# A change to a kernel

A Trainium2 kernel in Tile for eight cores. Each change is traced through the code before it is run; then its result is given, and at the end why.

## The inputs

From the reference program:

~~~python
kernel_name = 'mk_adj_resnorm_d4_adj_r2_82d9f9'
~~~

The reference program's inputs, by name, type and shape, before any split over the cores:

~~~text
x: bfloat16 [4096, 64]
adj: bfloat16 [4096, 4096]
L0_gnn_weight: bfloat16 [64, 64]
L0_gnn_bias: bfloat16 [64]
L1_gnn_W1: bfloat16 [64, 64]
L1_gnn_wih1: bfloat16 [192, 64]
L1_gnn_whh1: bfloat16 [192, 64]
L1_gnn_bih1: bfloat16 [192]
L1_gnn_bhh1: bfloat16 [192]
L1_gnn_W2: bfloat16 [64, 64]
L1_gnn_wih2: bfloat16 [192, 64]
L1_gnn_whh2: bfloat16 [192, 64]
L1_gnn_bih2: bfloat16 [192]
L1_gnn_bhh2: bfloat16 [192]
L2_gnn_W: bfloat16 [64, 64]
L3_gnn_W: bfloat16 [64, 128]
~~~

## The kernel

This version passes the check below.

~~~python
import ml_dtypes
import numpy as np
import concourse.bass as bass
import concourse.tile as tile
from concourse import mybir
DT = mybir.dt
ALU = mybir.AluOpType
AF = mybir.ActivationFunctionType
AX = mybir.AxisListType
ET = mybir.EngineType
NB = 8
CUT = 100.0
EPS = 1e-5
def input_shard_spec():
    return {"adj": (("core_a", "core_b", "hbm"), None)}
def kernel(tc, ins, outs):
    nc = tc.nc
    bf, f32, i16 = DT.bfloat16, DT.float32, DT.int16
    x, adj = ins["x"], ins["adj"]
    out = outs[0]
    pe = nc.tensor
    eye = np.eye(128, dtype=np.float32)
    tri = np.zeros((128, 128), dtype=np.float32)
    for p in range(128):
        tri[p, :p] = -128.0
    cen = np.kron(np.eye(2), np.eye(64) - 1.0 / 64.0).astype(np.float32)
    sel = np.zeros((128, 512), dtype=np.float32)
    for row, slot in ((0, 0), (1, 1), (2, 2), (3, 0), (4, 1), (5, 3)):
        sel[row, 128 * slot : 128 * slot + 128] = 1.0
    consts_np = np.concatenate(
        [eye, tri, np.full((128, 128), -128.0, np.float32), -128.0 * eye, cen, sel], axis=1
    ).astype(ml_dtypes.bfloat16)
    consts_d = nc.inline_tensor(consts_np, name="consts_np")
    with (
        tc.sbuf_pool(name="big", bufs=1) as big,
        tc.sbuf_pool(name="l0", bufs=5) as l0,
        tc.sbuf_pool(name="l0g", bufs=8) as l0g,
        tc.sbuf_pool(name="lw", bufs=2) as lw,
        tc.psum_pool(name="ps", bufs=1) as psp,
    ):
        banks = [psp.tile([128, 512], f32, name=f"bank{i}") for i in range(8)]
        consts = big.tile([128, 1152], bf, name="consts")
        ident = consts[:, 0:128]
        triw = consts[:, 128:256]
        onesw = consts[:, 256:384]
        m128 = consts[:, 384:512]
        cenw = consts[:, 512:640]
        selw = consts[:, 640:1152]
        nc.scalar.preload_act_table(AF.Abs_reciprocal_sqrt)
        xall = big.tile([128, NB, 256], bf, name="xall")
        adjr = [big.tile([128, 4, 512], bf, name=f"adjr{a}") for a in range(NB)]
        adjv = adj[:, :].rearrange("(p q) c -> p q c", q=4)
        sync_order = tc.manual_schedule(engines={ET.SP})
        sync_order.__enter__()
        nc.sync.dma_start(out=consts[:, 0:512], in_=consts_d[:, 0:512])
        def load_adj(a):
            nc.sync.dma_start(out=adjr[a][:], in_=adjv[:, :, 512 * a : 512 * a + 512])
        load_adj(7)
        load_adj(6)
        nc.sync.dma_start(out=consts[:, 512:1152], in_=consts_d[:, 512:1152])
        nc.sync.dma_start(out=xall[:], in_=x[:, :].rearrange("(a p t) f -> p a (t f)", a=NB, p=128))
        load_adj(5)
        xown = big.tile([128, 4, 64], bf, name="xown")
        pid = nc.gpsimd.partition_id()
        nc.gpsimd.dma_start(
            out=xown[:], in_=x[bass.ds(pid * 512, 512), :].rearrange("(p t) f -> p t f", t=4)
        )
        zt = big.tile([128, 512], bf, name="zt")
        nc.vector.memset(zt[:], 0.0)
        ones64 = big.tile([128, 64], bf, name="ones64")
        nc.vector.memset(ones64[:], 1.0)
        epst = big.tile([128, 1], f32, name="epst")
        nc.vector.memset(epst[:], EPS)
        gath = [[big.tile([128, NB, 128], bf, name=f"gath{k}{c}") for c in range(2)] for k in range(5)]
        adjT = [big.tile([128, 4, 512], bf, name=f"adjT{a}") for a in range(NB)]
        def bd_load(name, n, src):
            t = big.tile([128, n, 128], bf, name=name)
            nc.gpsimd.memset(t[:], 0.0)
            for h in range(2):
                s = slice(64 * h, 64 * h + 64)
                nc.sync.dma_start(out=t[s, :, s], in_=src)
            return t
        one = lambda w: w[:, :].unsqueeze(1)
        w0 = bd_load("w0", 1, one(ins["L0_gnn_weight"]))
        w2 = bd_load("w2", 1, one(ins["L2_gnn_W"]))
        load_adj(4)
        w3 = bd_load("w3", 2, ins["L3_gnn_W"][:, :].rearrange("o (s f) -> o s f", s=2))
        b0 = big.tile([128, 1], f32, name="b0")
        b0r = big.tile([128, 1], bf, name="b0r")
        for h in range(2):
            nc.sync.dma_start(
                out=b0r[64 * h : 64 * h + 64, :], in_=ins["L0_gnn_bias"][:].rearrange("(f o) -> f o", o=1)
            )
        nc.gpsimd.tensor_copy(b0[:], b0r[:])
        load_adj(3)
        gru_in = []
        for k in (1, 2):
            wih = bd_load(f"wih{k}", 3, ins[f"L1_gnn_wih{k}"][:, :].rearrange("(g o) f -> o g f", g=3))
            whh = bd_load(f"whh{k}", 3, ins[f"L1_gnn_whh{k}"][:, :].rearrange("(g o) f -> o g f", g=3))
            load_adj(4 - 2 * k)
            wd = bd_load(f"W{k}", 1, one(ins[f"L1_gnn_W{k}"]))
            bt = big.tile([128, 2, 64], bf, name=f"bt{k}")
            nc.gpsimd.memset(bt[:], 0.0)
            for i, nm in ((0, "bih"), (3, "bhh")):
                for h in range(2):
                    nc.sync.dma_start(
                        out=bt[i : i + 3, h, :], in_=ins[f"L1_gnn_{nm}{k}"][:].rearrange("(g f) -> g f", g=3)
                    )
            if k == 1:
                load_adj(1)
            gru_in.append((wd, wih, whh, bt))
        sync_order.__exit__(None, None, None)
        def bview(i, n):
            return banks[i][:].bitcast(bf)[:, 0:n]
        def mm(o, lhsT, rhs, start, stop):
            pe.matmul(o, lhsT=lhsT, rhs=rhs, start=start, stop=stop, skip_group_check=True)
        w02T = big.tile([128, 256], bf, name="w02T")
        w02c = big.tile([128, 256], bf, name="w02c")
        w0c, w2c = w02c[:, 0:128], w02c[:, 128:256]
        w3c = big.tile([128, 2, 128], bf, name="w3c")
        gru = []
        prep = []
        def prep_a():
            ps = bview(7, 256)
            pe.transpose(ps[:, 0:128], w0[:, 0, :], ident)
            pe.transpose(ps[:, 128:256], w2[:, 0, :], ident)
            nc.vector.tensor_copy(w02T[:], ps)
        def prep_b():
            ps = banks[7][:, 0:256]
            mm(ps[:, 0:128], w02T[:, 0:128], cenw, True, True)
            mm(ps[:, 128:256], w02T[:, 128:256], cenw, True, True)
            nc.vector.tensor_copy(w02c[:], ps)
        def prep_c():
            ps = banks[7][:, 0:256]
            mm(ps[:, 0:128], w3[:, 0, :], cenw, True, True)
            mm(ps[:, 128:256], w3[:, 1, :], cenw, True, True)
            nc.vector.tensor_tensor(w3c[:, 0, :], ps[:, 0:128], cenw, op=ALU.add)
            nc.vector.tensor_copy(w3c[:, 1, :], ps[:, 128:256])
        prep += [prep_a, prep_b, prep_c]
        for k in range(2):
            wd, wih, whh, bt = gru_in[k]
            wihT = big.tile([128, 384], bf, name=f"wihT{k}")
            wh = big.tile([128, 3, 128], bf, name=f"wh{k}")
            WT = big.tile([128, 128], bf, name=f"WT{k}")
            wi = big.tile([128, 3, 128], bf, name=f"wi{k}")
            gru.append((wi, wh, bt))
            def p1(wih=wih, wihT=wihT):
                ps = bview(7, 384)
                for g in range(3):
                    pe.transpose(ps[:, 128 * g : 128 * g + 128], wih[:, g, :], ident)
                nc.vector.tensor_copy(wihT[:], ps)
            def p2(whh=whh, wh=wh):
                ps = bview(7, 384)
                for g in range(3):
                    pe.transpose(ps[:, 128 * g : 128 * g + 128], whh[:, g, :], ident)
                nc.scalar.copy(wh[:].rearrange("p g o -> p (g o)"), ps)
            def p3(wd=wd, WT=WT):
                ps = bview(7, 128)
                pe.transpose(ps, wd[:, 0, :], ident)
                nc.vector.tensor_copy(WT[:], ps)
            def p4(WT=WT, wihT=wihT, wi=wi):
                ps = banks[7][:, 0:384]
                mm(ps, WT[:], wihT[:], True, True)
                nc.scalar.copy(wi[:].rearrange("p g o -> p (g o)"), ps)
            prep += [p1, p2, p3, p4]
        vl0 = l0.tile([128, 512], bf, name="vl")
        nc.gpsimd.memset(vl0[:], 0.0)
        nc.gpsimd.memset(vl0[0:1, :], -CUT)
        vl = {0: vl0}
        M, S2, V, W, G = {}, {}, {}, {}, {}
        agg0 = banks[5][:, 0:256]
        def tr(k, t):
            a = NB - 1 - k
            i = (2 * k + t // 2) % 3
            if t == 0:
                M[k] = l0.tile([128, 4, 512], bf, name="m")
                S2[k] = l0.tile([128, 2, 512], bf, name="s2")
                V[k] = l0.tile([128, 512], bf, name="v")
                W[k] = l0.tile([128, 4, 512], i16, name="w")
            pt = bview(i, 1024).rearrange("p (t n) -> p t n", t=2)
            for q in range(4):
                o = 256 * (q % 2) + 128 * (q // 2)
                pe.transpose(pt[:, t % 2, o : o + 128], adjr[a][:, q, t::4], ident)
            if t % 2 == 1:
                dst = adjT[a][:, t - 1 : t + 1, :]
                if t == 3 and k % 2 == 0:
                    nc.vector.tensor_copy(dst, pt)
                else:
                    nc.scalar.copy(dst, pt)
        def mask(k, tp):
            a = NB - 1 - k
            m = M[k]
            nc.vector.tensor_scalar(
                m[:, 2 * tp : 2 * tp + 2, :], adjT[a][:, 2 * tp : 2 * tp + 2, :], 0.0, None, op0=ALU.not_equal
            )
            nc.vector.tensor_tensor(S2[k][:, tp, :], m[:, 2 * tp, :], m[:, 2 * tp + 1, :], op=ALU.add)
            if tp == 1:
                eng = nc.vector if k in (0, NB - 1) else nc.gpsimd
                eng.tensor_tensor(V[k][:], S2[k][:, 0, :], S2[k][:, 1, :], op=ALU.add)
                if k < NB - 1:
                    vl[k + 1] = l0.tile([128, 512], bf, name="vl")
                    nc.gpsimd.tensor_tensor(vl[k + 1][:], vl[k][:], V[k][:], op=ALU.add)
        def chain(k, t, bank, base):
            ch = banks[bank][:]
            if base:
                mm(ch, onesw, vl[k][:], True, False)
                mm(ch, triw, V[k][:], False, True)
                if t == 1:
                    mm(ch, m128, S2[k][:, 1, :], False, True)
            else:
                mm(ch, m128, M[k][:, t + 1, :], False, True)
            if t != 0:
                G[k, t] = l0g.tile([128, 512], i16, name="g")
                nc.scalar.activation(G[k, t][:], ch, AF.Relu)
        def gate(k, t, bank):
            if t != 0:
                nc.vector.tensor_tensor(
                    W[k][:, t, :].bitcast(bf), G[k, t][:].bitcast(bf), M[k][:, t, :], op=ALU.mult
                )
            else:
                nc.vector.scalar_tensor_tensor(
                    W[k][:, t, :], banks[bank][:], 0.0, M[k][:, t, :], op0=ALU.max, op1=ALU.mult
                )
        def agg(k):
            a = NB - 1 - k
            for t in reversed(range(4)):
                for h in range(2):
                    mm(
                        agg0[64 * h : 64 * h + 64, :], xall[:, a, 64 * t : 64 * t + 64],
                        W[k][:, t, 256 * h : 256 * h + 256].bitcast(bf),
                        k == 0 and t == 3, k == NB - 1 and t == 0,
                    )
        CH = (3, 4, 6)
        order = {ET.PE, ET.Activation, ET.DVE}
        with tc.manual_schedule(engines=order):
            for _ in range(5):
                mm(banks[7][:], zt[:, 0:128], zt[:], True, True)
            for t in range(4):
                tr(0, t)
            mask(0, 0)
            mask(0, 1)
            for t in range(4):
                tr(1, t)
            mask(1, 0)
            steps = {}
            for k in range(6):
                for i in range(4):
                    steps[4 * k + 3 * i] = [(k, 3 - i, CH[k % 3], i == 0)]
            b6, b7 = (3, 1), (4, 2)
            for u, st in (
                (24, [(6, 3, b6[0], True)]),
                (25, [(6, 1, b6[1], True)]),
                (27, [(6, 2, b6[0], False)]),
                (28, [(6, 0, b6[1], False), (7, 3, b7[0], True)]),
                (29, [(7, 1, b7[1], True)]),
                (30, [(7, 2, b7[0], False)]),
                (31, [(7, 0, b7[1], False)]),
            ):
                steps[u] = steps.get(u, []) + st
            late = {u: [] for u in range(40)}
            for u, st in steps.items():
                for k, t, bank, base in st:
                    late[u + (1 if t == 0 or u >= 24 else 2)].append((k, t, bank))
            aggs = {4 * k + 12: k for k in range(5)} | {31: 5, 32: 6, 33: 7}
            for u in range(34):
                for st in steps.get(u, []):
                    chain(*st)
                for st in late[u]:
                    gate(*st)
                if u in aggs:
                    agg(aggs[u])
                kk, t = u // 4 + 2, u % 4
                if kk < NB:
                    tr(kk, t)
                if t == 0 and kk - 1 < NB:
                    mask(kk - 1, 1)
                if t == 3 and kk < NB:
                    mask(kk, 0)
                if u >= 19 and prep:
                    prep.pop(0)()
        PN, TF, GT, AG = (4, 6), (4, 6), (2, 3), (0, 1)
        DPS = 7
        cs = [slice(0, 128), slice(128, 256)]
        with (
            tc.collective(
                replica_groups=[list(range(8))], shared_outs=[g[:] for gg in gath for g in gg], sems=10
            ) as cc,
            tc.manual_schedule(engines={ET.PE}),
        ):
            pairs = [(a, t) for a in range(NB) for t in range(4)]
            left = list(pairs)
            def fill(n):
                for _ in range(n):
                    if left:
                        a, t = left.pop(0)
                        for h in range(2):
                            mm(
                                banks[DPS][64 * h : 64 * h + 64, 0:256], ones64[:],
                                adjT[a][:, t, 256 * h : 256 * h + 256], (a, t) == (0, 0), not left,
                            )
                    else:
                        mm(banks[5][:, 0:256], zt[:, 0:128], zt[:, 0:256], True, True)
            def pn(c):
                return banks[PN[c]][:, 0:128]
            def tf(c, i=0):
                return banks[TF[c]][:].bitcast(bf)[:, 512 + 128 * i : 640 + 128 * i]
            def gt(c, i):
                return banks[GT[c]][:, 128 * i : 128 * i + 128]
            def ag(c):
                return banks[AG[c]][:, 0:128]
            def to_feat(node, c, dst, i=0, eng=None):
                pe.transpose(tf(c, i), node, ident)
                nc.scalar.copy(dst, tf(c, i))
            def layer_norm(c, outs_):
                ss = lw.tile([128, 2], f32, name=f"ss{c}")
                for h in range(2):
                    sq = lw.tile([128, 64], bf, name=f"sq{c}{h}")
                    v = pn(c)[:, 64 * h : 64 * h + 64]
                    nc.scalar.activation(sq[:], v, AF.Square, accum_out=ss[:, h : h + 1])
                rs = lw.tile([128, 2], f32, name=f"rs{c}")
                nc.scalar.activation(rs[:], ss[:], AF.Abs_reciprocal_sqrt, bias=epst[:], scale=1.0 / 64.0)
                pv = pn(c).rearrange("p (h f) -> p h f", h=2)
                for o, ex in outs_:
                    sc = rs
                    if ex is not None:
                        sc = lw.tile([128, 2], f32, name=f"rse{c}")
                        nc.vector.tensor_tensor(sc[:], rs[:], ex, op=ALU.mult)
                    nc.vector.tensor_tensor(
                        o.rearrange("p (h f) -> p h f", h=2), pv,
                        sc[:].unsqueeze(2).to_broadcast([128, 2, 64]), op=ALU.mult,
                    )
            def send(k, c, payload):
                cc.remote_dma_broadcast_einops(
                    gath[k][c][:], payload, remote_sem=cc.sems[2 * k + c], repeat="R p f -> S p R f"
                )
            def recv(k):
                for c in range(2):
                    cc.wait_inc(cc.sems[2 * k + c], 16, acquire=[gath[k][c][:]])
            def spmm(k, p, c, start, stop, part=range(NB)):
                for a in part:
                    for t in range(2):
                        for h in range(2):
                            mm(
                                ag(c)[64 * h : 64 * h + 64, :], gath[k][p][:, a, 64 * t : 64 * t + 64],
                                adjT[a][:, 2 * p + t, 256 * h + 128 * c : 256 * h + 128 * c + 128],
                                start and (a, t) == (0, 0), stop and (a, t) == (NB - 1, 1),
                            )
            def node(name):
                return big.tile([128, 2, 128], bf, name=name)
            def feat(name):
                return big.tile([128, 256], bf, name=name)
            xoT = feat("xoT")
            xown2 = xown[:].rearrange("p (c h) f -> p c (h f)", c=2)
            for c in range(2):
                pe.transpose(tf(c), xown2[:, c, :], ident)
                nc.vector.tensor_scalar(xoT[:, cs[c]], tf(c), b0[:], None, op0=ALU.add)
            agg0s = feat("agg0s")
            for c in range(2):
                (nc.scalar.mul if c else nc.vector.tensor_scalar_mul)(
                    agg0s[:, cs[c]], agg0[:, cs[c]], float(2.0 ** (127 - CUT))
                )
            x1, x1T = node("x1"), feat("x1T")
            for c in range(2):
                mm(pn(c), xoT[:, cs[c]], cenw, True, False)
                mm(pn(c), agg0s[:, cs[c]], w0c, False, True)
            for c in range(2):
                layer_norm(c, [(x1[:, c, :], None)])
                send(0, c, x1[:, c, :])
            recv(0)
            fill(6)
            for c in range(2):
                to_feat(x1[:, c, :], c, x1T[:, cs[c]])
            def gru_pre(k, c, hT):
                wi, wh, bt = gru[k]
                mm(banks[GT[c]][:], bt[:].rearrange("o h f -> o (h f)"), selw, True, False)
                for i in (0, 1, 3):
                    mm(gt(c, i), wh[:, min(i, 2), :], hT[:, cs[c]], False, i == 3)
            def evac(c):
                ags = lw.tile([128, 128], bf, name=f"ags{c}")
                nc.vector.tensor_copy(ags[:], ag(c))
                return ags
            def gru_post(k, c, hT, ags):
                wi, wh, bt = gru[k]
                for i in (0, 2, 1):
                    mm(gt(c, i), wi[:, i, :], ags[:], False, True)
                r = lw.tile([128, 128], f32, name=f"r{c}")
                nc.scalar.activation(r[:], gt(c, 0), AF.Sigmoid)
                z = lw.tile([128, 128], bf, name=f"z{c}")
                nc.scalar.activation(z[:], gt(c, 1), AF.Sigmoid)
                omz = lw.tile([128, 128], bf, name=f"omz{c}")
                nc.scalar.activation(omz[:], gt(c, 1), AF.Sigmoid, scale=-1.0)
                t1 = lw.tile([128, 128], f32, name=f"t1{c}")
                nc.vector.tensor_tensor(t1[:], r[:], gt(c, 3), op=ALU.mult)
                t2 = lw.tile([128, 128], f32, name=f"t2{c}")
                nc.vector.tensor_tensor(t2[:], t1[:], gt(c, 2), op=ALU.add)
                zx = lw.tile([128, 128], bf, name=f"zx{c}")
                nc.vector.tensor_tensor(zx[:], z[:], hT[:, cs[c]], op=ALU.mult)
                n = lw.tile([128, 128], bf, name=f"n{c}")
                nc.scalar.activation(n[:], t2[:], AF.Tanh)
                t3 = lw.tile([128, 128], bf, name=f"t3{c}")
                nc.vector.tensor_tensor(t3[:], omz[:], n[:], op=ALU.mult)
                return t3, zx
            for c in range(2):
                gru_pre(0, c, x1T)
            fill(4)
            for c in range(2):
                spmm(0, 0, c, True, False)
            spmm(0, 1, 0, False, True)
            ags = evac(0)
            spmm(0, 1, 1, False, False, range(0, 5))
            tz = [gru_post(0, 0, x1T, ags)]
            spmm(0, 1, 1, False, True, range(5, NB))
            tz.append(gru_post(0, 1, x1T, evac(1)))
            fill(4)
            h1, h1T = node("h1"), feat("h1T")
            for c in range(2):
                t3, zx = tz[c]
                mm(pn(c), zx[:], ident, True, False)
                mm(pn(c), t3[:], ident, False, True)
                nc.vector.tensor_scalar(h1[:, c, :], pn(c), 0.0, None, op0=ALU.max)
                send(1, c, h1[:, c, :])
                fill(4)
            recv(1)
            for c in range(2):
                to_feat(h1[:, c, :], c, h1T[:, cs[c]])
            for c in range(2):
                gru_pre(1, c, h1T)
            fill(len(left))
            deg = big.tile([128, 256], f32, name="deg")
            rdeg = big.tile([128, 256], f32, name="rdeg")
            dcl = big.tile([128, 256], f32, name="dcl")
            dsq = big.tile([128, 256], f32, name="dsq")
            dinv = big.tile([128, 256], f32, name="dinv")
            dinvb = big.tile([128, 256], bf, name="dinvb")
            nc.vector.tensor_scalar(deg[:], banks[DPS][:, 0:256], 1.0, None, op0=ALU.add)
            for c in range(2):
                nc.vector.reciprocal(rdeg[:, cs[c]], deg[:, cs[c]])
            nc.vector.tensor_scalar(dcl[:], deg[:], 1e-35, None, op0=ALU.max)
            nc.scalar.activation(dsq[:], dcl[:], AF.Abs_reciprocal_sqrt)
            nc.vector.scalar_tensor_tensor(dinv[:], deg[:], 0.0, dsq[:], op0=ALU.is_gt, op1=ALU.mult)
            nc.vector.tensor_copy(dinvb[:], dinv[:])
            dnode = big.tile([128, 2, 2], f32, name="dnode")
            for c in range(2):
                spmm(1, 0, c, True, False)
            spmm(1, 1, 0, False, True)
            for c in range(2):
                pe.transpose(tf(c, 1), dinvb[:, cs[c]], ident)
                nc.vector.tensor_copy(dnode[:, c, :], tf(c, 1).rearrange("p (h f) -> p h f", h=2)[:, :, 0])
            ags = evac(0)
            spmm(1, 1, 1, False, False, range(0, 5))
            tz = [gru_post(1, 0, h1T, ags)]
            spmm(1, 1, 1, False, True, range(5, NB))
            tz.append(gru_post(1, 1, h1T, evac(1)))
            x2, y2, x2T, y2T = node("x2"), node("y2"), feat("x2T"), feat("y2T")
            for c in range(2):
                mm(pn(c), x1T[:, cs[c]], cenw, True, False)
            fill(4)
            for c in range(2):
                t3, zx = tz[c]
                hp = lw.tile([128, 128], bf, name=f"hp{c}")
                nc.vector.tensor_tensor(hp[:], t3[:], zx[:], op=ALU.add)
                hr = lw.tile([128, 128], bf, name=f"hr{c}")
                nc.vector.tensor_scalar(hr[:], hp[:], 0.0, None, op0=ALU.max)
                mm(pn(c), hr[:], cenw, False, True)
                fill(2)
            for c in range(2):
                layer_norm(c, [(y2[:, c, :], dnode[:, c, :]), (x2[:, c, :], None)])
                send(2, c, y2[:, c, :])
            recv(2)
            fill(4)
            for c in range(2):
                to_feat(y2[:, c, :], c, y2T[:, cs[c]])
                to_feat(x2[:, c, :], c, x2T[:, cs[c]], i=1)
            fill(6)
            def tail(k, scale, w):
                for c in range(2):
                    spmm(k, 0, c, k != 2, False)
                a = [lw.tile([128, 128], bf, name=f"ags{c}") for c in range(2)]
                spmm(k, 1, 0, False, True)
                nc.vector.tensor_tensor(a[0][:], ag(0), scale[:, cs[0]], op=ALU.mult)
                spmm(k, 1, 1, False, False, range(0, 5))
                mm(pn(0), a[0][:], w, False, True)
                spmm(k, 1, 1, False, True, range(5, NB))
                nc.vector.tensor_tensor(a[1][:], ag(1), scale[:, cs[1]], op=ALU.mult)
                fill(2)
                mm(pn(1), a[1][:], w, False, True)
                fill(6)
            for c in range(2):
                mm(ag(c), ident, y2T[:, cs[c]], True, False)
                mm(pn(c), x2T[:, cs[c]], cenw, True, False)
            tail(2, dinv, w2c)
            x3, x3T = node("x3"), feat("x3T")
            for c in range(2):
                layer_norm(c, [(x3[:, c, :], None)])
                send(3, c, x3[:, c, :])
            recv(3)
            for c in range(2):
                to_feat(x3[:, c, :], c, x3T[:, cs[c]])
            for c in range(2):
                mm(pn(c), x3T[:, cs[c]], w3c[:, 0, :], True, False)
            fill(8)
            tail(3, rdeg, w3c[:, 1, :])
            x4 = node("x4")
            for c in range(2):
                layer_norm(c, [(x4[:, c, :], None)])
                send(4, c, x4[:, c, :])
            recv(4)
            outv = out[:, :].rearrange("(a p c h) f -> c p a (h f)", a=NB, p=128, c=2)
            for c in range(2):
                (nc.scalar if c else nc.sync).dma_start(out=outv[c], in_=gath[4][c][:])
~~~

## The check

Each version is built for the chip and then run in the instruction-level simulator with its race detector on. The run must end, and the outputs must be finite and agree with the reference within bounds. A version can fail by a data race, a semaphore race, a deadlock, NaN or inf, wrong values, a read of memory that it has not written, or a refusal by the build. The simulator fills memory that was never written with NaN and refuses most reads of bytes that still belong to an earlier tile. Tile gives a tile its slot at its first write; tiles of one tag take their slots in the order in which the code first writes them, while other ready work may be reordered; a deadlock over slots is found when the kernel is built.

## Change 1, to the kernel above

~~~diff
--- before.py
+++ after.py
@@ -33,8 +33,7 @@
     consts_d = nc.inline_tensor(consts_np, name="consts_np")
     with (
         tc.sbuf_pool(name="big", bufs=1) as big,
-        tc.sbuf_pool(name="l0", bufs=5) as l0,
-        tc.sbuf_pool(name="l0g", bufs=8) as l0g,
+        tc.sbuf_pool(name="l0", bufs=4) as l0,
         tc.sbuf_pool(name="lw", bufs=2) as lw,
         tc.psum_pool(name="ps", bufs=1) as psp,
     ):
@@ -52,12 +51,15 @@
         adjv = adj[:, :].rearrange("(p q) c -> p q c", q=4)
         sync_order = tc.manual_schedule(engines={ET.SP})
         sync_order.__enter__()
-        nc.sync.dma_start(out=consts[:, 0:512], in_=consts_d[:, 0:512])
+        nc.sync.dma_start(out=consts[:, 0:128], in_=consts_d[:, 0:128])
         def load_adj(a):
             nc.sync.dma_start(out=adjr[a][:], in_=adjv[:, :, 512 * a : 512 * a + 512])
-        load_adj(7)
+        for i in range(2):
+            nc.sync.dma_start(
+                out=adjr[7][:, 2 * i : 2 * i + 2, :], in_=adjv[:, 2 * i : 2 * i + 2, 3584:4096]
+            )
+        nc.sync.dma_start(out=consts[:, 128:1152], in_=consts_d[:, 128:1152])
         load_adj(6)
-        nc.sync.dma_start(out=consts[:, 512:1152], in_=consts_d[:, 512:1152])
         nc.sync.dma_start(out=xall[:], in_=x[:, :].rearrange("(a p t) f -> p a (t f)", a=NB, p=128))
         load_adj(5)
         xown = big.tile([128, 4, 64], bf, name="xown")
@@ -71,7 +73,9 @@
         nc.vector.memset(ones64[:], 1.0)
         epst = big.tile([128, 1], f32, name="epst")
         nc.vector.memset(epst[:], EPS)
-        gath = [[big.tile([128, NB, 128], bf, name=f"gath{k}{c}") for c in range(2)] for k in range(5)]
+        gath = [[big.tile([128, NB, 128], bf, name=f"gath{k}{c}")[:] for c in range(2)] for k in range(4)]
+        gout = big.tile([128, NB, 256], bf, name="gout")
+        gath.append([gout[:, :, 128 * c : 128 * c + 128] for c in range(2)])
         adjT = [big.tile([128, 4, 512], bf, name=f"adjT{a}") for a in range(NB)]
         def bd_load(name, n, src):
             t = big.tile([128, n, 128], bf, name=name)
@@ -131,7 +135,7 @@
             mm(ps[:, 128:256], w02T[:, 128:256], cenw, True, True)
             nc.vector.tensor_copy(w02c[:], ps)
         def prep_c():
-            ps = banks[7][:, 0:256]
+            ps = banks[5][:, 0:256]
             mm(ps[:, 0:128], w3[:, 0, :], cenw, True, True)
             mm(ps[:, 128:256], w3[:, 1, :], cenw, True, True)
             nc.vector.tensor_tensor(w3c[:, 0, :], ps[:, 0:128], cenw, op=ALU.add)
@@ -145,21 +149,21 @@
             wi = big.tile([128, 3, 128], bf, name=f"wi{k}")
             gru.append((wi, wh, bt))
             def p1(wih=wih, wihT=wihT):
-                ps = bview(7, 384)
+                ps = bview(5, 384)
                 for g in range(3):
                     pe.transpose(ps[:, 128 * g : 128 * g + 128], wih[:, g, :], ident)
                 nc.vector.tensor_copy(wihT[:], ps)
             def p2(whh=whh, wh=wh):
-                ps = bview(7, 384)
+                ps = bview(5, 384)
                 for g in range(3):
                     pe.transpose(ps[:, 128 * g : 128 * g + 128], whh[:, g, :], ident)
                 nc.scalar.copy(wh[:].rearrange("p g o -> p (g o)"), ps)
             def p3(wd=wd, WT=WT):
-                ps = bview(7, 128)
+                ps = bview(5, 128)
                 pe.transpose(ps, wd[:, 0, :], ident)
                 nc.vector.tensor_copy(WT[:], ps)
             def p4(WT=WT, wihT=wihT, wi=wi):
-                ps = banks[7][:, 0:384]
+                ps = banks[5][:, 0:384]
                 mm(ps, WT[:], wihT[:], True, True)
                 nc.scalar.copy(wi[:].rearrange("p g o -> p (g o)"), ps)
             prep += [p1, p2, p3, p4]
@@ -168,6 +172,7 @@
         nc.gpsimd.memset(vl0[0:1, :], -CUT)
         vl = {0: vl0}
         M, S2, V, W, G = {}, {}, {}, {}, {}
+        pts = {}
         agg0 = banks[5][:, 0:256]
         def tr(k, t):
             a = NB - 1 - k
@@ -177,29 +182,30 @@
                 S2[k] = l0.tile([128, 2, 512], bf, name="s2")
                 V[k] = l0.tile([128, 512], bf, name="v")
                 W[k] = l0.tile([128, 4, 512], i16, name="w")
+                G[k] = l0.tile([128, 4, 512], i16, name="g")
             pt = bview(i, 1024).rearrange("p (t n) -> p t n", t=2)
             for q in range(4):
                 o = 256 * (q % 2) + 128 * (q // 2)
                 pe.transpose(pt[:, t % 2, o : o + 128], adjr[a][:, q, t::4], ident)
             if t % 2 == 1:
                 dst = adjT[a][:, t - 1 : t + 1, :]
-                if t == 3 and k % 2 == 0:
+                if k == 0:
+                    nc.vector.tensor_scalar(M[k][:, t - 1 : t + 1, :], pt, 0.0, None, op0=ALU.not_equal)
+                    nc.scalar.copy(dst, pt)
+                elif t == 3:
                     nc.vector.tensor_copy(dst, pt)
                 else:
                     nc.scalar.copy(dst, pt)
-        def mask(k, tp):
-            a = NB - 1 - k
+        def mask(k):
+            nc.vector.tensor_scalar(M[k][:], adjT[NB - 1 - k][:], 0.0, None, op0=ALU.not_equal)
+        def sums(k):
             m = M[k]
-            nc.vector.tensor_scalar(
-                m[:, 2 * tp : 2 * tp + 2, :], adjT[a][:, 2 * tp : 2 * tp + 2, :], 0.0, None, op0=ALU.not_equal
-            )
-            nc.vector.tensor_tensor(S2[k][:, tp, :], m[:, 2 * tp, :], m[:, 2 * tp + 1, :], op=ALU.add)
-            if tp == 1:
-                eng = nc.vector if k in (0, NB - 1) else nc.gpsimd
-                eng.tensor_tensor(V[k][:], S2[k][:, 0, :], S2[k][:, 1, :], op=ALU.add)
-                if k < NB - 1:
-                    vl[k + 1] = l0.tile([128, 512], bf, name="vl")
-                    nc.gpsimd.tensor_tensor(vl[k + 1][:], vl[k][:], V[k][:], op=ALU.add)
+            nc.vector.tensor_tensor(S2[k][:], m[:, 0::2, :], m[:, 1::2, :], op=ALU.add)
+            eng = nc.vector if k in (0, NB - 1) else nc.gpsimd
+            eng.tensor_tensor(V[k][:], S2[k][:, 0, :], S2[k][:, 1, :], op=ALU.add)
+            if k < NB - 1:
+                vl[k + 1] = l0.tile([128, 512], bf, name="vl")
+                nc.gpsimd.tensor_tensor(vl[k + 1][:], vl[k][:], V[k][:], op=ALU.add)
         def chain(k, t, bank, base):
             ch = banks[bank][:]
             if base:
@@ -209,18 +215,12 @@
                     mm(ch, m128, S2[k][:, 1, :], False, True)
             else:
                 mm(ch, m128, M[k][:, t + 1, :], False, True)
-            if t != 0:
-                G[k, t] = l0g.tile([128, 512], i16, name="g")
-                nc.scalar.activation(G[k, t][:], ch, AF.Relu)
-        def gate(k, t, bank):
-            if t != 0:
-                nc.vector.tensor_tensor(
-                    W[k][:, t, :].bitcast(bf), G[k, t][:].bitcast(bf), M[k][:, t, :], op=ALU.mult
-                )
-            else:
-                nc.vector.scalar_tensor_tensor(
-                    W[k][:, t, :], banks[bank][:], 0.0, M[k][:, t, :], op0=ALU.max, op1=ALU.mult
-                )
+            nc.scalar.activation(G[k][:, t, :], ch, AF.Relu)
+        def gate(k, p):
+            sl = slice(2 * p, 2 * p + 2)
+            nc.vector.tensor_tensor(
+                W[k][:, sl, :].bitcast(bf), G[k][:, sl, :].bitcast(bf), M[k][:, sl, :], op=ALU.mult
+            )
         def agg(k):
             a = NB - 1 - k
             for t in reversed(range(4)):
@@ -233,57 +233,65 @@
         CH = (3, 4, 6)
         order = {ET.PE, ET.Activation, ET.DVE}
         with tc.manual_schedule(engines=order):
-            for _ in range(5):
+            for _ in range(7):
                 mm(banks[7][:], zt[:, 0:128], zt[:], True, True)
             for t in range(4):
                 tr(0, t)
-            mask(0, 0)
-            mask(0, 1)
+            sums(0)
             for t in range(4):
                 tr(1, t)
-            mask(1, 0)
-            steps = {}
+            steps = {u: [] for u in range(36)}
+            gates = {u: [] for u in range(36)}
             for k in range(6):
                 for i in range(4):
-                    steps[4 * k + 3 * i] = [(k, 3 - i, CH[k % 3], i == 0)]
-            b6, b7 = (3, 1), (4, 2)
+                    steps[4 * k + 1 + 3 * i].append((k, 3 - i, CH[k % 3], i == 0))
+                gates[4 * k + 9].append((k, 1))
+                gates[4 * k + 12].append((k, 0))
             for u, st in (
-                (24, [(6, 3, b6[0], True)]),
-                (25, [(6, 1, b6[1], True)]),
-                (27, [(6, 2, b6[0], False)]),
-                (28, [(6, 0, b6[1], False), (7, 3, b7[0], True)]),
-                (29, [(7, 1, b7[1], True)]),
-                (30, [(7, 2, b7[0], False)]),
-                (31, [(7, 0, b7[1], False)]),
+                (25, (6, 3, 3, True)),
+                (27, (6, 2, 3, False)),
+                (29, (7, 3, 4, True)),
+                (29, (6, 1, 3, False)),
+                (30, (7, 1, 2, True)),
+                (31, (6, 0, 3, False)),
+                (32, (7, 2, 4, False)),
+                (33, (7, 0, 2, False)),
             ):
-                steps[u] = steps.get(u, []) + st
-            late = {u: [] for u in range(40)}
-            for u, st in steps.items():
-                for k, t, bank, base in st:
-                    late[u + (1 if t == 0 or u >= 24 else 2)].append((k, t, bank))
-            aggs = {4 * k + 12: k for k in range(5)} | {31: 5, 32: 6, 33: 7}
-            for u in range(34):
-                for st in steps.get(u, []):
+                steps[u].append(st)
+            gates[28].append((6, 1))
+            gates[32].append((6, 0))
+            gates[33].append((7, 1))
+            gates[34].append((7, 0))
+            aggs = {4 * k + 14: k for k in range(5)} | {32: 5, 33: 6, 35: 7}
+            for u in range(36):
+                kk, t = u // 4 + 2, u % 4
+                for st in steps[u]:
                     chain(*st)
-                for st in late[u]:
-                    gate(*st)
                 if u in aggs:
                     agg(aggs[u])
-                kk, t = u // 4 + 2, u % 4
                 if kk < NB:
                     tr(kk, t)
-                if t == 0 and kk - 1 < NB:
-                    mask(kk - 1, 1)
-                if t == 3 and kk < NB:
-                    mask(kk, 0)
-                if u >= 19 and prep:
+                mk = kk - 1
+                if t == 0 and mk == 7:
+                    mask(mk)
+                if t in (0, 1):
+                    for g in gates[u]:
+                        gate(*g)
+                if t == 0 and mk < 7:
+                    mask(mk)
+                if t == 1 and mk < NB:
+                    sums(mk)
+                if t in (2, 3):
+                    for g in gates[u]:
+                        gate(*g)
+                if u >= 26 and u % 2 == 0 and len(prep) > 9:
                     prep.pop(0)()
         PN, TF, GT, AG = (4, 6), (4, 6), (2, 3), (0, 1)
         DPS = 7
         cs = [slice(0, 128), slice(128, 256)]
         with (
             tc.collective(
-                replica_groups=[list(range(8))], shared_outs=[g[:] for gg in gath for g in gg], sems=10
+                replica_groups=[list(range(8))], shared_outs=[g for gg in gath[:4] for g in gg] + [gout[:]], sems=10
             ) as cc,
             tc.manual_schedule(engines={ET.PE}),
         ):
@@ -331,11 +339,11 @@
                     )
             def send(k, c, payload):
                 cc.remote_dma_broadcast_einops(
-                    gath[k][c][:], payload, remote_sem=cc.sems[2 * k + c], repeat="R p f -> S p R f"
+                    gath[k][c], payload, remote_sem=cc.sems[2 * k + c], repeat="R p f -> S p R f"
                 )
             def recv(k):
                 for c in range(2):
-                    cc.wait_inc(cc.sems[2 * k + c], 16, acquire=[gath[k][c][:]])
+                    cc.wait_inc(cc.sems[2 * k + c], 16, acquire=[gath[k][c]])
             def spmm(k, p, c, start, stop, part=range(NB)):
                 for a in part:
                     for t in range(2):
@@ -370,6 +378,10 @@
             fill(6)
             for c in range(2):
                 to_feat(x1[:, c, :], c, x1T[:, cs[c]])
+            prep_c, p1, p2, p3, p4, r1, r2, r3, r4 = prep
+            p2()
+            p1()
+            p3()
             def gru_pre(k, c, hT):
                 wi, wh, bt = gru[k]
                 mm(banks[GT[c]][:], bt[:].rearrange("o h f -> o (h f)"), selw, True, False)
@@ -402,7 +414,8 @@
                 return t3, zx
             for c in range(2):
                 gru_pre(0, c, x1T)
-            fill(4)
+            p4()
+            fill(2)
             for c in range(2):
                 spmm(0, 0, c, True, False)
             spmm(0, 1, 0, False, True)
@@ -411,7 +424,9 @@
             tz = [gru_post(0, 0, x1T, ags)]
             spmm(0, 1, 1, False, True, range(5, NB))
             tz.append(gru_post(0, 1, x1T, evac(1)))
-            fill(4)
+            r1()
+            r2()
+            fill(3)
             h1, h1T = node("h1"), feat("h1T")
             for c in range(2):
                 t3, zx = tz[c]
@@ -419,8 +434,11 @@
                 mm(pn(c), t3[:], ident, False, True)
                 nc.vector.tensor_scalar(h1[:, c, :], pn(c), 0.0, None, op0=ALU.max)
                 send(1, c, h1[:, c, :])
-                fill(4)
+                fill(3)
             recv(1)
+            r3()
+            r4()
+            prep_c()
             for c in range(2):
                 to_feat(h1[:, c, :], c, h1T[:, cs[c]])
             for c in range(2):
@@ -505,6 +523,4 @@
                 layer_norm(c, [(x4[:, c, :], None)])
                 send(4, c, x4[:, c, :])
             recv(4)
-            outv = out[:, :].rearrange("(a p c h) f -> c p a (h f)", a=NB, p=128, c=2)
-            for c in range(2):
-                (nc.scalar if c else nc.sync).dma_start(out=outv[c], in_=gath[4][c][:])
+            nc.sync.dma_start(out=out[:, :].rearrange("(a p t) f -> p a (t f)", a=NB, p=128), in_=gout[:])
~~~

### Trace

1. Hunks in the diff's order.
- Pools: `l0` goes from `bufs=5` to `bufs=4`; `l0g` is removed.
- Loads: `consts` is split at column 128, `adjr[7]` is loaded in two halves, and `consts[:, 128:1152]` goes before `load_adj(6)`.
- `gath[0..3]` become access patterns; `gath[4]` becomes two column slices of `gout` [128, 8, 256].
- `prep_c` and p1 to p4 move from bank 7 to bank 5.
- `tr`: `G[k]` is now one [128, 4, 512] i16 tile, tag "g", in `l0`. For k = 0, `M[0]` is written straight from PSUM banks 0 and 1.
- `mask(k)` becomes one whole-tile instruction; `sums(k)` writes `S2`, `V` and `vl[k+1]`.
- `chain` always applies Relu into `G[k]`; `gate(k, p)` handles two t at once.
- The step tables are new: 36 steps, 7 warmup matmuls, gates in their own table, and the prep pops changed.
- `shared_outs`, `send` and `recv` follow the new `gath`.
- The remaining preps are called inside the collective section, with smaller fills.
- The output becomes one DMA from `gout`.

2. Space. Per slot the `l0` tags take m 4096, s2 2048, v 1024, w 4096, g 4096 and vl 1024, together 16384 bytes; four slots give 65536. Before, it was 12288 * 5 + 1024 * 8 = 69632. `gout` at 4096 replaces two gath tiles of 2048 each. The total falls, so space closes.

3. Loads. `ident` is columns 0:128, written by the first DMA. The `adjr[7]` halves cover q 0:2 and 2:4, and columns 3584:4096 are 512*7 onwards. `triw`, `onesw`, `m128`, `cenw` and `selw` all lie in 128:1152, written by the second constants DMA. Every byte has a writer before its reader in program order, and Tile adds the semaphores.

4. Masks of k = 0. `tr(0,1)` and `tr(0,3)` write `M[0][:, 0:2]` and `[:, 2:4]` from `pt`, a bf16 view of PSUM. The Trainium skill allows VectorE to read any dtype from PSUM at element alignment, and the output is in SBUF. ScalarE reads the same bank for `adjT[7]`; a same-bank pair of engines is serialised by Tile's tracker. `sums(0)` follows on DVE. This closes.

5. PSUM chains. k = 0..5 use bank 3, 4, 6, 3, 4, 6. Chain k runs at steps 4k+1, 4k+4, 4k+7, 4k+10. For bank 3: k = 0 ends at 10, k = 3 runs 13 to 22, k = 6 starts at 25. Bank 4: k = 4 runs 17 to 27, k = 7 starts at 29. Bank 6: k = 5 runs 21 to 31. Bank 2 takes (7,1) at 30, after the last transposes at u = 23. For k = 6, t = 3, 2, 1, 0 all go on bank 3 at 25, 27, 29, 31; the t = 1 entry carries base True, so it restarts the group with `start` True and adds `m128 * S2[:, 1]`, which stands for t = 2 and 3. The value is the same as continuing. This closes.

6. Slots, tags g and w. `G[4]` is first written at u = 17, and `G[0]` is last read by gate (0,0) at u = 12. `G[7]` is first written at 29, and `G[3]` is last read at 24. `W[4]` is first written at 25, and `agg(0)` is at 14. `W[7]` is first written at 33, and `agg(3)` is at 26. Both close with four slots.

7. Slots, tags s2, v and vl. `sums(7)` runs at u = 25, and the last reads of `S2[3]` and `V[3]` are in k = 3's chain, started at 13; its t = 1 step at 19 has base False. `vl[3]` is read at 13 by the chain and by `sums(3)`. These close.

8. Slots, tag m. Each later `M[k]` is first written by `mask(k)` at u = 4(k-1). The question is whether the tile four before has already been read for the last time. Its last reader is `gate(k-4, 0)`, at 4(k-4)+12 = 4(k-1), the same step. Order within the step therefore decides.
- k = 4, u = 12: the body runs `if t in (0, 1): for g in gates[u]: gate(*g)`, which is gate (0,0), and then `if t == 0 and mk < 7: mask(mk)`. Gate (0,0) precedes `mask(4)`, so slot 0 comes free.
- k = 5, u = 16: gate (1,0), then `mask(5)`. Free.
- k = 6, u = 20: gate (2,0), then `mask(6)`. Free.
- k = 7, u = 24: kk = 8 and mk = 7, so `if t == 0 and mk == 7: mask(mk)` runs first. Only afterwards come `gates[24]`, which hold (3,0) because 4*3+12 = 24.

9. Who holds the slots at `mask(7)`. `M[3]` still has gate (3,0) to come, reading `M[3][:, 0:2, :]`. `M[4]` has chain steps to 26 and gates 25 and 28. `M[5]` has gates 29 and 32. `M[6]` was written at 20 and has gates 28 and 32. Those are four live tiles in four slots, and `M[7]` is the fifth. `M[7]` was named in `tr(7, 0)` at u = 20, but its slot is taken at its first write, which is `mask(7)`.

10. Can gate (3,0) move ahead? Both instructions are DVE work inside `with tc.manual_schedule(engines=order)` with `order = {ET.PE, ET.Activation, ET.DVE}`, so their DVE order is the written one. The Trainium skill also gives VectorE a strict FIFO queue. `mask(7)` waits for the release of `M[3]`, and that release waits for gate (3,0), which stands behind `mask(7)`. This is a cycle, with no data-dependent escape. Five slots would have absorbed it; this diff sets four.

11. Remaining places. The prep list holds 11 entries; `len(prep) > 9` pops `prep_a` at 26 and `prep_b` at 28, leaving 9 for the nine-name unpack. Bank 5 preps come after `agg0s` has copied `agg0`. `fill` touches bank 5 only once `left` is empty. p1 and p3 precede p4; r1 to r4 precede `gru_post(1, ...)`. `prep_c` writes `w3c` before its use with x3. `gout` slices are acquired through `acquire=[gath[k][c]]`, and the output view (a p t) matches channel layout c, h, f. None fails ahead of step 10.

12. Weighing: the new accesses to PSUM and to `gout` close. The slot cycle on tag "m" holds on every schedule and is met while slots are allocated, before any value is computed. The forecast is a deadlock found at build, with `mask(7)` waiting for the slot that gate (3,0) behind it must free.

Verdict before the run: it deadlocks (chance of passing: 4 in 100).

### Result

The version deadlocked.

~~~text
concourse.bass_interp.DeadlockException: Deadlock detected!
Tile m_495 (needed by I-542, InstTensorScalarPtr from kernel.py::200) is waiting for a slot of tag 'm' (without tag= or offset=, a tile's tag is its name) of pool 'l0' (bufs=4); all of that tag's slots are held by m_328, m_363, m_401, m_448.
If the tiles on a line above must be live at the same time, raise bufs= for their tag or give some of them another tag.
Core 0, ins I-543, InstTensorTensor from kernel.py::221 deadlocked waiting for instruction I-542, InstTensorScalarPtr from kernel.py::200 to start in instruction I-543
Core 0, ins I-547, InstTensorTensor from kernel.py::221 deadlocked waiting for instruction I-543, InstTensorTensor from kernel.py::221 to start in instruction I-547
Core 0, ins I-548, InstTensorTensor from kernel.py::203 deadlocked waiting for instruction I-542, InstTensorScalarPtr from kernel.py::200 to complete in instruction I-548
Core 0, ins I-548, InstTensorTensor from kernel.py::203 deadlocked waiting for instruction I-547, InstTensorTensor from kernel.py::221 to start in instruction I-548
Core 0, ins I-549, InstTensorTensor from kernel.py::205 deadlocked waiting for instruction I-548, InstTensorTensor from kernel.py::203 to complete in instruction I-549
Core 0, ins I-556, InstMatmult from kernel.py::120 deadlocked waiting for instruction I-543, InstTensorTensor from kernel.py::221 to complete in instruction I-556
Core 0, ins I-557, InstMatmult from kernel.py::120 deadlocked waiting for instruction I-543, InstTensorTensor from kernel.py::221 to complete in instruction I-557
Core 0, ins I-557, InstMatmult from kernel.py::120 deadlocked waiting for instruction I-556, InstMatmult from kernel.py::120 to start in instruction I-557
Core 0, ins I-558, InstMatmult from kernel.py::120 deadlocked waiting
~~~

## Trying a fix

Steps 8 to 10 found it: m_495 is `M[7]`, I-542 `mask(7)`, and I-543 gate (3,0), queued behind it. Putting `mask(7)` after `gates[24]` cures this. A neighbouring order slip: at u = 32 `agg(5)` reads `W[5]` before gate (5,0) writes it; it must follow that gate.

~~~diff
--- before.py
+++ after.py
@@ -263,5 +263,5 @@
             gates[33].append((7, 1))
             gates[34].append((7, 0))
-            aggs = {4 * k + 14: k for k in range(5)} | {32: 5, 33: 6, 35: 7}
+            aggs = {4 * k + 14: k for k in range(5)} | {33: 5, 34: 6, 35: 7}
             for u in range(36):
                 kk, t = u // 4 + 2, u % 4
@@ -273,10 +273,8 @@
                     tr(kk, t)
                 mk = kk - 1
-                if t == 0 and mk == 7:
-                    mask(mk)
                 if t in (0, 1):
                     for g in gates[u]:
                         gate(*g)
-                if t == 0 and mk < 7:
+                if t == 0 and mk < NB:
                     mask(mk)
                 if t == 1 and mk < NB:
~~~

Gate (3,0) now releases `M[3]` before `mask(7)` needs a slot, so four slots hold `M[4]` to `M[7]`. `agg(5)`, `agg(6)` and `agg(7)` at 33, 34 and 35 follow their gates at 32, 32 and 34. `W[7]` at 33 needs only `agg(3)` at 26, so the later sums add no slot cycle. Space is unchanged. The risk left is in the moved preps and the `gout` slices, which the first run never reached. Chance of passing: 86 in 100.

The patched version passed the check.

The pass confirms that the cycle is gone with four slots, and that the moved preps and `gout` slices meet the check; it was not run on a chip. The patch cures both order faults. It gives up running `mask(7)` ahead of gate (3,0). `agg(6)` moves from 33 to 34 only because `aggs` holds one k for each step and 33 now holds `agg(5)`; its own gate (6,0) is at 32. The `agg(5)` fault rests on the code.

## Why change 1 failed

For the slots, the deciding rule is in the check's description: a tile takes its slot at its first write, in the written order. A first write that waits for a slot must therefore stand after the last read that frees it, when both are on one engine held to written order. For k = 4, 5 and 6 the gate is written ahead of `mask(mk)`, so four slots suffice there. Before the change, gate (3,0) stood at step 22, ahead of `mask(7, 0)` at 23, so the last trip met no such wait on tag "m", and `bufs=5` left a slot to spare.

For the sums, the rule is that a read follows the write of its bytes in program order. Tile adds waits for the dependencies as written and does not move a read behind a later write. Before the change, `late` put gate (5,0) at 30, so `agg(5)` at 31 followed it; the loop also ran the gates of a step before `agg`. The change put `agg` ahead of the gates inside a step and put `agg(5)` in the step of its own gate, 32. The build stopped first, so this fault never showed in a message.

On a chip. The build stops while the instructions are being ordered, so no program exists and nothing reaches a chip.

The trace in hindsight. The forecast was right, by the real cause. Steps 8 to 10 decided it.

False in step 5: "k = 4 runs 17 to 27" (last step 4*4+10 = 26); "k = 5 runs 21 to 31" (ends at 30); "the t = 1 entry carries base True, so it restarts the group" (the code has `(29, (6, 1, 3, False))`; base True belongs to (7, 1)). False in step 7: that the last read of `S2[3]` is in k = 3's chain. `chain` reads `S2` only under `if base:` with `t == 1`, which k = 3 never meets, so the last read of `S2[3]` is the add into `V[3]` in `sums(3)` at u = 9. The slot still comes free before `sums(7)` at 25. None affects the verdict.

Missed: `agg(5)` stands ahead of gate (5,0) in step 32, so `W[5][:, 0:2]` would be read before it is written. No run met this alone; the patched version has `agg(5)` at 33. The first result settles the slot question only.

To carry over. When a pool loses slots and a software-pipelined loop is reordered, list for each tile its first write and the last read of the tile whose slot it needs, down to the order inside one step, including special cases for the last trip. Compare each consumer's step with its producer's in the same way.
